# A change to a kernel

A Trainium2 kernel in raw Bass. Each change is traced through the code before it is run; then its result is given, and at the end why.

## The inputs

From the reference program:

~~~python
kernel_name = 'mk_perceiver_d2_seqx_r4_3cf217'
~~~

The reference program's inputs, by name, type and shape:

~~~text
x: float32 [128, 32, 256]
ctx_1024: float32 [128, 257, 256]
mask_BxSxS2_ik1: int32 [128, 32, 257]
L0_xattn_Wq: float32 [256, 256]
L0_xattn_bq: float32 [256]
L0_xattn_Wk: float32 [256, 256]
L0_xattn_bk: float32 [256]
L0_xattn_Wv: float32 [256, 256]
L0_xattn_bv: float32 [256]
L0_xattn_Wo: float32 [256, 256]
L0_xattn_bo: float32 [256]
L0_attn_W_in: float32 [512, 256]
L0_attn_conv_w: float32 [256, 3]
L0_attn_W_x: float32 [96, 256]
L0_attn_W_dt: float32 [256, 64]
L0_attn_b_dt: float32 [256]
L0_attn_A_log: float32 [256, 16]
L0_attn_D_param: float32 [256]
L0_attn_W_C: float32 [256, 16]
L0_attn_W_out: float32 [256, 256]
L0_ffn_w1: float32 [1024, 256]
L0_ffn_b1: float32 [1024]
L0_ffn_w2: float32 [256, 1024]
L0_ffn_b2: float32 [256]
L1_xattn_Wq: float32 [256, 256]
L1_xattn_Wk: float32 [256, 256]
L1_xattn_Wv: float32 [256, 256]
L1_xattn_Wo: float32 [256, 256]
L1_attn_w_qkv: float32 [256, 768]
L1_attn_w_proj: float32 [256, 256]
L1_attn_b_proj: float32 [256]
L1_ffn_switch_w: float32 [256, 8]
L1_ffn_switch_b: float32 [8]
L1_ffn_w1: float32 [8, 256, 1024]
L1_ffn_b1: float32 [8, 1024]
L1_ffn_w2: float32 [8, 1024, 256]
L1_ffn_b2: float32 [8, 256]
~~~

## The kernel

This version passes the check below. Parts that the changes do not touch are left out, as marked.

~~~python
from contextlib import ExitStack
import numpy as np
import concourse.bass as bass
from concourse import mybir
F32 = mybir.dt.float32
F16 = mybir.dt.float16
F8 = mybir.dt.float8e4
BF16 = mybir.dt.bfloat16
I32 = mybir.dt.int32
U32 = mybir.dt.uint32
ALU = mybir.AluOpType
ACT = mybir.ActivationFunctionType
AX = mybir.AxisListType
P = 128
D = 256
NB, T, S2 = 128, 32, 257
TOK = NB * T
NT = TOK // P
H, DH = 16, 16
GB = P // T
C = D // P
EPS = 1e-5
WS = 64.0
PS = 4096.0
BIG = 1.0e30
def wait(eng, sem, value):
    if isinstance(value, int) and value <= 0:
        return
    eng.wait_ge(sem, value)
# ... lines 30 to 51 left out
    def sb(self, name, shape, dt):
        return self.ctx.enter_context(self.nc.sbuf_tensor(f"{self.name}_{name}", shape, dt))
    def ps(self, name, shape, dt=F32):
        return self.ctx.enter_context(self.nc.psum_tensor(f"{self.name}_{name}", shape, dt))
    def sem(self, name):
        sem = self.ctx.enter_context(self.nc.semaphore(f"{self.name}_{name}"))
        self.numbers.append(sem.num)
        return sem
def wait_apart(eng, sem, value, passed):
    if isinstance(value, int) and value <= 0:
        return
    eng.wait_ge(sem, value)
    if not isinstance(value, int):
        eng.sem_inc(passed, 1)
# ... lines 66 to 126 left out
        at = bass.ds(g, 1)
        dve.tensor_scalar(out, self.xres[:, bass.ds(g * D, D)], self.norm["mean"][:, at], self.norm["rstd"][:, at],
                          ALU.subtract, ALU.mult).then_inc(self.done, 1)
def softmax_attention(nc, d, xres, con, norm):
    RG, LAST = 2, S2 - 1
    SC = 0.25 / (WS * WS)
    with ExitStack() as ctx:
        sp = Space(nc, ctx, "x0")
        sb, ps, sem = sp.sb, sp.ps, sp.sem
# ... lines 136 to 140 left out
        def parts(name, shape, turns):
# ... lines 142 to 162 stand in the diff
        oT = [sb(f"oT{n}", [P, C, GB, T], F32) for n in range(2)]
        (obp,) = parts("ob", [P, C, P], 1)
        vx_dram = nc.dram_tensor("x0_vx", (2, NB, 4, D), F16, kind="Internal").ap()
        psK, psV, psO, psM = ps("psK", [P, 512]), ps("psV", [P, 512]), ps("psO", [P, 512]), ps("psM", [P, 512])
        psS, psT = ps("psS", [P, RG * 512]), ps("psT", [P, 1024])
# ... lines 168 to 176 stand in the diff
        norm_tile = LayerNorm(sp, xres, norm)
# ... lines 178 to 187 stand in the diff
        LASTI = NT // 2 - 1
# ... lines 189 to 193 left out
        def exists(i, c, off):
            return not isinstance(i, int) or 0 <= i * 8 + c + off < NB
        def at(i, c, off):
            return i + (c + off) // 8, (c + off) % 8
        def flat(t):
            return t[:].rearrange("p a b -> p (a b)")
# ... lines 200 to 204 left out
        def _(sync):
            for t, k in ((bq, "q"), (bk, "k"), (bv, "v")):
# ... lines 207 to 213 stand in the diff
                wait_apart(sync, ctx_split, (g - 1) * GB, sync_passed)
                sync.dma_start(ctx32[gp][:], d["ctxT"][bass.ds(g, 1)].rearrange("a p j c s -> (a p) j c s")[:, :, :, 0:LAST])\
                    .then_inc(ctx_in[gp], 16)
            def load_mask(i, gp):
# ... lines 218 to 225 stand in the diff
                for r in range(3):
# ... lines 227 to 239 stand in the diff
                        load(i, gp)
                    if not (isinstance(i, int) and i * 2 + gp == 0):
                        load_mask(i, gp)
                    load_vx(i, gp)
# ... lines 244 to 250 stand in the diff
                hi, lo = ctxp[gp]
                b = g * GB + j
                wait_apart(pool, ctx_in[gp], i * 16 + 16, pool_passed)
                wait_apart(pool, v_mm, b - 7, pool_passed)
                src = ctx32[gp][:, j]
                pool.tensor_scalar(hi[:, j], src, 1.0, 1.0, ALU.mult, ALU.mult).then_inc(ctx_hi, 1)
                pool.wait_ge(ctx_hi, b + 1)
# ... lines 258 to 265 stand in the diff
                pool.wait_ge(q_lo, g + 1)
                wait(pool, s_mm, (g - 1) * GB)
                for k in range(2):
                    src = qp[k][:].rearrange("p c (j q) -> p (c j) q", q=T)
                    pool.tensor_tensor(
                        qbd[gp][k][:].rearrange("p c j h q -> p (c j) h q"),
                        src.unsqueeze(2).to_broadcast([P, C * GB, 4, T]),
                        con["mask4h"][:].unsqueeze(1).unsqueeze(3).to_broadcast([P, C * GB, 4, T]), ALU.mult)\
                        .then_inc(qbd_ready, 1)
            def own_rows(i, gp):
                g = i * 2 + gp
                wait_apart(pool, vxr_in[gp], (i + 1) * 48, pool_passed)
                wait_apart(pool, pv_mm, (g - 1) * GB, pool_passed)
                pool.tensor_tensor(vxm[gp][:], vxr[gp][:].unsqueeze(1).to_broadcast([96, GB, D]), con["vmask"][:], ALU.mult)\
                    .then_inc(vxm_ready, 1)
            def add_bo(i, gp):
                g = i * 2 + gp
# ... lines 283 to 302 stand in the diff
            spread(0, 0)
            split(0, 0, 2)
            split(0, 0, 3)
            own_rows(0, 0)
# ... lines 307 to 329 stand in the diff
                prods = [p for a, b in zip(lhs, rhs) for p in split_products(a, b)]
                for m, (a, b) in enumerate(prods):
                    last = pe.matmul(out, a, b, start=m == 0, stop=m == len(prods) - 1)
                return last
            def part(pair, f):
                return (f(pair[0]), f(pair[1]))
# ... lines 336 to 359 left out
            def output(i, gp):
                g = i * 2 + gp
                pe.wait_ge(ob_lo, g + 1)
# ... lines 363 to 369 stand in the diff
                pe.wait_ge(sx_taken, i * 8 + c + 1)
# ... lines 371 to 376 left out
            def turn_taken(i, c):
                j, g = c % 4, i * 2 + c // 4
                if c % 2 == 0 and exists(i, c, -2):
                    pe.wait_ge(px_lo, i * 4 + c // 2)
# ... lines 381 to 405 left out
            def scores(i, c):
                b, j, gp = i * 8 + c, c % GB, c // 4
# ... lines 408 to 434 stand in the diff
                                            prob[c % 2][:, h, kt * P:(kt + 1) * P], con["ident"][:])
                last.then_inc(t_mm, 1)
# ... lines 437 to 443 stand in the diff
                    for half in range(C):
                        to = (half * 2 + j % 2) * 64
                        for v, p in ((0, 0), (0, 1), (1, 0)):
                            for cg in range(4):
                                frm = (half * 2 + cg // 2) * P + cg % 2 * 64
                                last = pe.matmul(psO[32 * cg:32 * cg + 32, to:to + 64],
                                                 V[c % 4][v][:, kt, half * P + 32 * cg:half * P + 32 * cg + 32],
# ... lines 451 to 462 stand in the diff
                        for cg in range(4):
# ... lines 464 to 473 stand in the diff
            keys(0, 0)
# ... lines 475 to 477 left out
            values(0, 0)
# ... lines 479 to 488 stand in the diff
                        if c % 2 == 1:
# ... lines 490 to 501 left out
        def _(act):
            def hi_xn(i, gp):
# ... lines 504 to 506 left out
                act.activation(flat(xnp[0]), psA, ACT.Copy).then_inc(xn_hi, 1)
# ... lines 508 to 514 left out
            def hi_px(i, c):
                q = i * 4 + c // 2
                act.wait_ge(pxT_mm, q)
# ... lines 518 to 537 stand in the diff
                wait(act, s_mm, b - 3)
                for h in range(C):
                    last = act.activation(K[c % 4][0][:, h, :], psK[:, h * LAST:(h + 1) * LAST], ACT.Identity,
                                          bias=bk[:, h:h + 1])
                last.then_inc(k_hi, 1)
            def hi_v(i, c):
                b = i * 8 + c
                act.wait_ge(v_mm, b + 1)
                wait(act, pv_mm, b - 3)
                act.activation(flat(V[c % 4][0]), psV[:], ACT.Copy).then_inc(v_hi, 1)
            def extract(i, c):
                gp, jp = c // 4, c % 4 // 2
                act.wait_ge(o_full, i * 4 + (c // 2 + 1))
                act.activation(pair_of(oT[gp], jp), own_cols(0), ACT.Copy,
                               scale=con["mask2"][:, 0:1]).then_inc(o_part, 1)
            def hi_ob(i, gp):
                g = i * 2 + gp
                act.wait_ge(o_ext, (g + 1) * 2)
                wait(act, wo_mm, g)
                for h in range(C):
# ... lines 558 to 564 stand in the diff
            for h in range(C):
                last = act.activation(kxp[0][:, h, :], psK[:, h * NB:(h + 1) * NB], ACT.Identity, bias=bk[:, h:h + 1])
            last.then_inc(kx_hi, 1)
            act.wait_ge(vx_mm, 1)
            act.activation(vxp[0][:], psV[:, 0:D], ACT.Copy).then_inc(vx_hi, 1)
# ... lines 570 to 573 left out
            def body(i):
                for c in range(8):
                    j, ahead = c % 4, (i + c // 4, 1 - c // 4)
# ... lines 577 to 589 stand in the diff
                        hi_px(i, c)
# ... lines 591 to 597 left out
        def _(dve):
# ... lines 599 to 602 left out
            def lo_xn(i, gp, pairs):
                g = i * 2 + gp
                dve.wait_ge(xn_hi, g + 1)
                wait(dve, px_hi, pairs)
                dve.tensor_tensor(flat(xnp[1]), psA, flat(xnp[0]), ALU.subtract).then_inc(xn_lo, 1)
            def lo_q(i, gp):
                g = i * 2 + gp
                dve.wait_ge(q_hi, g + 1)
                for h in range(C):
                    last = dve.scalar_tensor_tensor(qp[1][:, h, :], psA[:, h * P:(h + 1) * P], bq[:, h:h + 1],
# ... lines 613 to 644 stand in the diff
                dve.scalar_tensor_tensor(px3[64:96, :], psX[64:96, :], PS, px3[64:96, :], ALU.mult, ALU.subtract)\
                    .then_inc(px_lo, 1)
            def lo_k(i, c):
                b = i * 8 + c
                dve.wait_ge(k_hi, b + 1)
                wait(dve, s_mm, b - 3)
# ... lines 651 to 654 left out
            def lo_v(i, c):
                b = i * 8 + c
                dve.wait_ge(v_hi, b + 1)
                wait(dve, pv_mm, b - 3)
                dve.tensor_tensor(flat(V[c % 4][1]), psV[:], flat(V[c % 4][0]), ALU.subtract).then_inc(v_lo, 1)
            def extract(i, c):
                q = i * 4 + c // 2
                gp, jp = c // 4, c % 4 // 2
# ... lines 663 to 670 stand in the diff
                for h in range(C):
                    last = dve.scalar_tensor_tensor(obp[1][:, h, :], oT[gp][:, h].rearrange("p j t -> p (j t)"),
                                                    bv[:, h:h + 1], obp[0][:, h, :], ALU.add, ALU.subtract)
                last.then_inc(ob_lo, 1)
            def residual(i, gp):
                g = i * 2 + gp
                dve.wait_ge(wo_mm, g + 1)
# ... lines 678 to 684 stand in the diff
            dve.tensor_tensor(lastp[1][:], last32[:], lastp[0][:], ALU.subtract).then_inc(last_lo, 1)
# ... lines 686 to 693 left out
            dve.tensor_tensor(vxp[1][:], psV[:, 0:D], vxp[0][:], ALU.subtract).then_inc(vx_lo, 1)
            dve.wait_ge(kx_lo, 1)
            for k in range(2):
                dve.tensor_tensor(kx[k][:].rearrange("p c b r -> p (c b) r"),
                                  flat(kxp[k]).unsqueeze(2).to_broadcast([P, C * NB, RG]),
                                  strip[:].unsqueeze(1).to_broadcast([P, C * NB, RG]), ALU.mult).then_inc(kx_ready, 1)
# ... lines 700 to 704 left out
            def body(i):
                for c in range(8):
# ... lines 707 to 721 stand in the diff
                        lo_q(*ahead)
# ... lines 723 to 735 left out
def sigmoid_attention(nc, d, xres, con, norm):
    RG, LAST = 2, S2 - 1
    SC = 0.25 / (WS * WS)
    with ExitStack() as ctx:
        sp = Space(nc, ctx, "x1")
        sb, ps, sem = sp.sb, sp.ps, sp.sem
# ... lines 742 to 750 left out
        kx = sb("kx", [P, C, NB], F32)
        (vxp,) = parts("vx", [P, D], 1)
        vxr = [sb(f"vxr{n}", [64, GB, D], F16) for n in range(2)]
# ... lines 754 to 758 left out
        qbd = parts("qbd", [P, C, GB, 4, T], 2)
        K, V = parts("k", [P, C, LAST], 4), parts("v", [P, 2, D], 4)
        pT = parts("pT", [P, RG, 2, C * P], 4)
        px32 = sb("px32", [64, P], F32)
        px3 = [sb(f"px3_{n}", [64, P], F16) for n in range(2)]
        oT = [sb(f"oT{n}", [P, C, GB, T], F32) for n in range(2)]
        (obp,) = parts("ob", [P, C, P], 1)
        vx_dram = nc.dram_tensor("x1_vx", (2, NB, D), F16, kind="Internal").ap()
        psK, psV, psO, psM = ps("psK", [P, 512]), ps("psV", [P, 512]), ps("psO", [P, 512]), ps("psM", [P, 512])
        psS = [ps(f"psS{n}", [P, RG * 512]) for n in range(2)]
        psA, psX = psM[:, 0:256], psM[0:64, 256:384]
        const_in, ctx_in = sem("const_in"), [sem(f"ctx_in{n}") for n in range(2)]
        vx_out, vxr_in = sem("vx_out"), [sem(f"vxr_in{n}") for n in range(2)]
        pool_passed, sync_passed = sem("pool_passed"), sem("sync_passed")
# ... lines 773 to 778 left out
        px_mm, px_sig, px_hi, px_lo = (sem(k) for k in ("px_mm", "px_sig", "px_hi", "px_lo"))
        k_mm, k_hi, k_lo, v_mm, v_hi, v_lo = (sem(k) for k in ("k_mm", "k_hi", "k_lo", "v_mm", "v_hi", "v_lo"))
        s_mm, sig_done, pt_hi, pt_lo, pv_mm = (sem(k) for k in ("s_mm", "sig_done", "pt_hi", "pt_lo", "pv_mm"))
        o_part, o_ext, ob_hi, ob_lo, wo_mm, x_done = (sem(k) for k in (
            "o_part", "o_ext", "ob_hi", "ob_lo", "wo_mm", "x_done"))
        block = ctx.enter_context(nc.Block())
        LASTI = NT // 2 - 1
# ... lines 786 to 790 left out
        def exists(i, c, off):
            return not isinstance(i, int) or 0 <= i * 8 + c + off < NB
        def at(i, c, off):
            return i + (c + off) // 8, (c + off) % 8
        def flat(t):
            return t[:].rearrange("p a b -> p (a b)")
# ... lines 797 to 832 left out
            def split(i, gp, j):
                g = i * 2 + gp
                hi, lo = ctxp[gp]
                b = g * GB + j
                wait_apart(pool, ctx_in[gp], i * 16 + 16, pool_passed)
                wait_apart(pool, v_mm, b - 7, pool_passed)
                src = ctx32[gp][:, j]
                pool.tensor_scalar(hi[:, j], src, 1.0, 1.0, ALU.mult, ALU.mult).then_inc(ctx_hi, 1)
                pool.wait_ge(ctx_hi, b + 1)
                pool.tensor_tensor(lo[:, j], src, hi[:, j], ALU.subtract).then_inc(ctx_split, 1)
# ... lines 843 to 853 left out
            def own_rows(i, gp):
                g = i * 2 + gp
                wait_apart(pool, vxr_in[gp], (i + 1) * 64, pool_passed)
                wait_apart(pool, pv_mm, (g - 1) * GB, pool_passed)
                pool.tensor_tensor(vxm[gp][:], vxr[gp][:], own_head[:].unsqueeze(1).to_broadcast([64, GB, D]), ALU.mult)\
                    .then_inc(vxm_ready, 1)
# ... lines 860 to 880 left out
            def products(out, lhs, rhs):
                prods = [p for a, b in zip(lhs, rhs) for p in split_products(a, b)]
                for m, (a, b) in enumerate(prods):
                    last = pe.matmul(out, a, b, start=m == 0, stop=m == len(prods) - 1)
                return last
            def part(pair, f):
                return (f(pair[0]), f(pair[1]))
# ... lines 888 to 1041 left out
            def hi_pT(i, c):
                b = i * 8 + c
                act.wait_ge(sig_done, b + 1)
                wait(act, pv_mm, b - 3)
                act.activation(pT[c % 4][0][:].rearrange("p r k n -> p (r k n)"), psS[c % 2][:], ACT.Copy, scale=PS)\
                    .then_inc(pt_hi, 1)
# ... lines 1048 to 1122 left out
            def lo_pT(i, c):
                b = i * 8 + c
                dve.wait_ge(pt_hi, b + 1)
                wait(dve, pv_mm, b - 3)
                dve.scalar_tensor_tensor(pT[c % 4][1][:].rearrange("p r k n -> p (r k n)"), psS[c % 2][:], PS,
                                         pT[c % 4][0][:].rearrange("p r k n -> p (r k n)"), ALU.mult, ALU.subtract)\
                    .then_inc(pt_lo, 1)
# ... lines 1130 to 1195 left out
        sb, ps, sem = sp.sb, sp.ps, sp.sem
# ... lines 1197 to 1208 left out
        const_in, wq_ready = sem("const_in"), sem("wq_ready")
# ... lines 1210 to 1214 left out
        LASTI = NI - 1
# ... lines 1216 to 1336 left out
def state_space(nc, d, xres, con, norm):
    NS, R, NQ = 16, 64, 4
    HS = NS // 2
    ST = 2 * P
# ... lines 1341 to 1344 left out
        sb, ps, sem = sp.sb, sp.ps, sp.sem
# ... lines 1346 to 1368 left out
        S = [sb(f"s{q}", [P, HS, ST], F32) for q in range(NQ)]
# ... lines 1370 to 1375 left out
        psS = [ps(f"psS{n}", [P, 512]) for n in range(2)]
        const_in, rate_exp, rate_ready, zeroed = sem("const_in"), sem("rate_exp"), sem("rate_ready"), sem("zeroed")
# ... lines 1378 to 1384 left out
        sync_passed = sem("sync_passed")
        a_done, bx_done, scan_done, s_mm = sem("a_done"), sem("bx_done"), sem("scan_done"), sem("s_mm")
# ... lines 1387 to 1389 left out
        LASTI = NST // U - 1
# ... lines 1391 to 1395 left out
        def exists(i, c, off):
            return not isinstance(i, int) or 0 <= U * i + c + off < NST
        def flat(t):
            return t[:].rearrange("p c t -> p (c t)")
# ... lines 1400 to 1441 left out
            def products(out, lhs, rhs):
                prods = [p for a, b in zip(lhs, rhs) for p in split_products(a, b)]
                for m, (a, b) in enumerate(prods):
                    last = pe.matmul(out, a, b, start=m == 0, stop=m == len(prods) - 1)
                return last
            def part(pair, f):
                return (f(pair[0]), f(pair[1]))
# ... lines 1449 to 1740 left out
def self_attention(nc, d, xres, con, norm):
    ST, NST = 2 * P, NT // 2
    U, V4 = 4, H // 4
    SC = 0.25 / (WS * WS)
    with ExitStack() as ctx:
        sp = Space(nc, ctx, "a1")
        sb, ps, sem = sp.sb, sp.ps, sp.sem
# ... lines 1748 to 1755 left out
        qp, K = parts("q", [P, C, ST], 2), parts("k", [P, C, ST], 2)
        vp = parts("vp", [P, 2 * D], 2)
        V = parts("v", [P, GB, 2 * D], U)
        qbd = parts("qbd", [P, C, 2 * GB, 4, T], 2)
        prob = [sb(f"prob{n}", [P, V4 * GB, T], F32) for n in range(2)]
        mx, sm, rs = ([sb(f"{k}{n}", [P, V4 * GB], F32) for n in range(2)] for k in ("mx", "sm", "rs"))
        (pT,) = parts("pT", [P, V4, 4 * T], 1)
        o = sb("o", [P, C * GB, T], F32)
        (obp,) = parts("ob", [P, C, P], 1)
        psXV, psQK, psT, psY = (ps(k, [P, 512]) for k in ("psXV", "psQK", "psT", "psY"))
        psS, psO = ps("psS", [P, 2, 512]), ps("psO", [P, 1024])
        const_in = sem("const_in")
# ... lines 1768 to 1772 left out
        s_mm, s_add, s_max, s_sub, exp_done = (sem(k) for k in ("s_mm", "s_add", "s_max", "s_sub", "exp_done"))
        s_sum, r_ready, p_norm, t_mm, pt_hi, pt_lo = (sem(k) for k in ("s_sum", "r_ready", "p_norm", "t_mm", "pt_hi", "pt_lo"))
        pv_mm, o_part, o_ext, ob_hi, ob_lo = (sem(k) for k in ("pv_mm", "o_part", "o_ext", "ob_hi", "ob_lo"))
        y_mm, b_added, x_done = sem("y_mm"), sem("b_added"), sem("x_done")
        block = ctx.enter_context(nc.Block())
        LASTI = NST // U - 1
# ... lines 1779 to 1783 left out
        def exists(i, c, off, per=2):
            return not isinstance(i, int) or 0 <= per * U * i + c + off < per * NST
        def flat(t):
            return t.rearrange("p a b -> p (a b)")
# ... lines 1788 to 1795 left out
            def spread(i, c, k, h):
                n = i * U + c
                pool.wait_ge(q_lo, n + 1)
                wait(pool, s_mm, (n - 1) * 2)
                pool.tensor_tensor(
                    qbd[c % 2][k][:, h], qp[c % 2][k][:, h, :].rearrange("p (j q) -> p j q", q=T).unsqueeze(2)
                    .to_broadcast([P, 2 * GB, 4, T]),
                    con["mask4h"][:].unsqueeze(1).unsqueeze(3).to_broadcast([P, 2 * GB, 4, T]), ALU.mult)\
                    .then_inc(qbd_ready, 1)
# ... lines 1805 to 1842 left out
            def products(out, lhs, rhs):
                prods = [p for a, b in zip(lhs, rhs) for p in split_products(a, b)]
                for m, (a, b) in enumerate(prods):
                    last = pe.matmul(out, a, b, start=m == 0, stop=m == len(prods) - 1)
                return last
            def part(pair, f):
                return (f(pair[0]), f(pair[1]))
# ... lines 1850 to 1893 left out
            def transposes(i, c):
                g = i * 2 * U + c
                pe.wait_ge(p_norm, g + 1)
                wait(pe, pt_lo, g)
                for v in range(V4):
                    last = pe.transpose(psT[:, v * P:(v + 1) * P], prob[c % 2][:, v * GB:(v + 1) * GB, :]
                                        .rearrange("p j k -> p (j k)"), con["ident"][:])
                last.then_inc(t_mm, 1)
# ... lines 1902 to 1967 left out
            def hi_pT(i, c):
                g = i * 2 * U + c
                act.wait_ge(t_mm, g + 1)
                wait(act, pv_mm, g)
                act.activation(flat(pT[0][:]), psT[:], ACT.Copy, scale=PS).then_inc(pt_hi, 1)
# ... lines 1973 to 2055 left out
            def lo_pT(i, c):
                g = i * 2 * U + c
                dve.wait_ge(pt_hi, g + 1)
                dve.scalar_tensor_tensor(flat(pT[1][:]), psT[:], PS, flat(pT[0][:]), ALU.mult, ALU.subtract)\
                    .then_inc(pt_lo, 1)
# ... lines 2061 to 2106 left out
def experts(nc, d, xres, con, norm, out):
    E, F = 8, 1024
    FC = F // P
# ... lines 2110 to 2115 left out
        sb = sp.sb
# ... lines 2117 to 2129 left out
        sb, ps, sem = sp.sb, sp.ps, sp.sem
# ... lines 2131 to 2149 left out
        psL, psR = ps("psL", [P, 512]), ps("psR", [P, 512])
        const_in, pad_ready, pad_out = sem("const_in"), sem("pad_ready"), sem("pad_out")
# ... lines 2152 to 2157 left out
        passed, pool_passed, x_copied, meta_copied = sem("passed"), sem("pool_passed"), sem("x_copied"), sem("meta_copied")
        placed = [sem(f"placed{n}") for n in range(U)]
        block = ctx.enter_context(nc.Block())
        LASTI = ROUNDS - 1
# ... lines 2162 to 2344 left out
def expert_tiles(nc, con, W, b1, b2, owner, rows_dram, out):
    SLOTS, PIECE, FC, U = owner.shape[1], 2048, 8, 8
# ... lines 2347 to 2349 left out
        sb, ps, sem = sp.sb, sp.ps, sp.sem
# ... lines 2351 to 2355 left out
        bias = [sb(f"bias{n}", [P, FC], F32) for n in range(2)]
# ... lines 2357 to 2365 left out
        passed, pool_passed, act_passed, pe_passed, dve_passed = (sem(k) for k in (
            "passed", "pool_passed", "act_passed", "pe_passed", "dve_passed"))
        block = ctx.enter_context(nc.Block())
        LASTI = (SLOTS + U - 1) // U - 1
# ... lines 2370 to 2374 left out
        def exists(i, c, off):
            return not isinstance(i, int) or 0 <= i * U + c + off < SLOTS
        def at(i, c, off):
            return i + (c + off) // U, (c + off) % U
# ... lines 2379 to 2579 left out
def constants():
    p = np.arange(P)
    mask2 = ((p[:, None] % 32) // DH == np.arange(2)[None, :]).astype(np.float32)
    mask4 = ((p[:, None] % 64) // DH == np.arange(4)[None, :]).astype(np.float32)
    r = np.arange(96) % 32
# ... lines 2585 to 2591 stand in the diff
    head_sum = np.ascontiguousarray(own_head.astype(np.float32).T.reshape(C, P, 64).transpose(1, 0, 2))
    pos = np.arange(T, dtype=np.float32) * np.float32((1.0 + np.sqrt(5.0)) / 2.0) % np.float32(1.0)
    phi = np.log(np.exp(-np.abs(pos[:, None] - pos[None, :])) + np.float32(1e-8)).astype(np.float32)
    slots, tiles = (TOK + 8 * (P - 1)) // P, np.arange(NT + 1)
    router = {"rt_tri": (p[:, None] < p[None, :]).astype(np.float32), "rt_ones": np.ones((P, P), np.float32),
              "rt_desc": np.tile(8.0 - np.arange(8), (P, 1)).astype(np.float32),
              "rt_slot": np.tile(np.arange(slots), (P, 1)).astype(np.float32),
              "rt_tokid": (tiles[None, :] * P + p[:, None]).astype(np.int32)}
    return {**router, **strips, "x1_own_head": own_head, "x1_head_sum": head_sum, "con_mask4h": mask4.astype(np.float16), "con_row4": (p[:, None] // T == np.arange(GB)[None, :]).astype(np.float32),
            "con_phi": np.tile(phi, (P // T, 1)),
# ... lines 2602 to 2639 left out
~~~

## The check

Each version is built for the chip and then run in the instruction-level simulator with its race detector on. The run must end, and the outputs must be finite and agree with the reference within bounds. A version can fail by a data race, a semaphore race, a deadlock, NaN or inf, wrong values, a read of memory that it has not written, or a refusal by the build. The simulator fills memory that was never written with NaN and refuses most reads of bytes that still belong to an earlier tile.

## Change 1, to the kernel above

~~~diff
--- before.py
+++ after.py
@@ -142,21 +142,22 @@
             return [(sb(f"{name}h{n}", shape, F16), sb(f"{name}l{n}", shape, F16)) for n in range(turns)]
         ctx32 = [sb(f"ctx32_{n}", [P, GB, C, LAST], F32) for n in range(2)]
         ctxp = parts("ctx", [P, GB, C, LAST], 2)
-        mraw = sb("mraw", [P, GB, S2], I32)
-        masked = [sb(f"masked{n}", [P, GB, S2], F32) for n in range(2)]
+        mraw = sb("mraw", [96, GB, S2], I32)
+        masked = [sb(f"masked{n}", [96, GB, S2], BF16) for n in range(2)]
         last32 = sb("last32", [P, C, NB], F32)
         (lastp,), (kxp,), (kx,) = parts("last", [P, C, NB], 1), parts("kxp", [P, C, NB], 1), parts("kx", [P, C, NB, RG], 1)
         (vxp,) = parts("vx", [P, D], 1)
         vxr = [sb(f"vxr{n}", [96, D], F16) for n in range(2)]
         vxm = [sb(f"vxm{n}", [96, GB, D], F16) for n in range(2)]
-        strip, head_rows, token = sb("strip", [P, RG], F16), sb("head_rows", [P, 64], F32), sb("token", [P, T], F32)
+        strip, token, token4 = sb("strip", [P, RG], F16), sb("token", [P, T], F32), sb("token4", [96, P], BF16)
+        ones2, last_ones = sb("ones2", [P, 2, 32], F16), sb("last_ones", [96, GB, 4, 2, 32], F16)
         xn = sb("xn", [P, D], F32)
         (xnp,), (qp,) = parts("xn", [P, C, P], 1), parts("q", [P, C, P], 1)
         qbd = parts("qbd", [P, C, GB, 4, T], 2)
         K, V = parts("k", [P, C, LAST], 4), parts("v", [P, 2, D], 4)
-        prob = [sb(f"prob{n}", [P, 4, S2], F32) for n in range(2)]
-        low, sm, rs = ([sb(f"{k}{n}", [P, 4], F32) for n in range(2)] for k in ("low", "sm", "rs"))
-        rsel = [sb(f"rsel{n}", [P, 2, 4, T], F32) for n in range(2)]
+        prob = [sb(f"prob{n}", [P, 4, LAST], F32) for n in range(2)]
+        mx, top, nm, dx = ([sb(f"{k}{n}", [P, 4], F32) for n in range(2)] for k in ("mx", "top", "nm", "dx"))
+        rs = sb("rs", [P, C, 2, T], F32)
         pT = parts("pT", [P, 2, 512], 2)
         px = [sb(f"px{n}", [P, 96], F32) for n in range(2)]
         px3 = sb("px3", [96, P], F16)
@@ -168,9 +169,10 @@
         psA, psX, psSx = psM[:, 0:256], psM[0:96, 256:384], psM[:, 384:400]
         psR = psO[:, 256:384]
         const_in, bias_ready, zeroed = sem("const_in"), sem("bias_ready"), sem("zeroed")
+        token_ready = sem("token_ready")
         ctx_in, mask_in, mask_used = [sem(f"ctx_in{n}") for n in range(2)], sem("mask_in"), sem("mask_used")
         vx_out, vxr_in = sem("vx_out"), [sem(f"vxr_in{n}") for n in range(2)]
-        pool_passed, sync_passed, dve_passed = sem("pool_passed"), sem("sync_passed"), sem("dve_passed")
+        pool_passed, sync_passed = sem("pool_passed"), sem("sync_passed")
         last_hi, last_lo, kx_mm, kx_hi, kx_lo, kx_ready, vx_mm, vx_hi, vx_lo = (sem(k) for k in (
             "last_hi", "last_lo", "kx_mm", "kx_hi", "kx_lo", "kx_ready", "vx_mm", "vx_hi", "vx_lo"))
         ctx_hi, ctx_split, vxm_ready = sem("ctx_hi"), sem("ctx_split"), sem("vxm_ready")
@@ -178,10 +180,10 @@
         xnT_mm, xn_hi, xn_lo = sem("xnT_mm"), sem("xn_hi"), sem("xn_lo")
         q_mm, q_hi, q_lo, qbd_ready = (sem(k) for k in ("q_mm", "q_hi", "q_lo", "qbd_ready"))
         k_mm, k_hi, k_lo, v_mm, v_hi, v_lo = (sem(k) for k in ("k_mm", "k_hi", "k_lo", "v_mm", "v_hi", "v_lo"))
-        s_mm, sx_taken, s_max, exp_done, r_ready, r_spread = (sem(k) for k in (
-            "s_mm", "sx_taken", "s_max", "exp_done", "r_ready", "r_spread"))
+        s_mm, s_max, top_ready, sx_taken, nm_ready, exp_done, r_ready = (sem(k) for k in (
+            "s_mm", "s_max", "top_ready", "sx_taken", "nm_ready", "exp_done", "r_ready"))
         t_mm, pt_hi, pt_lo, pv_mm = sem("t_mm"), sem("pt_hi"), sem("pt_lo"), sem("pv_mm")
-        px_put, pxT_mm, px_hi, px_lo = sem("px_put"), sem("pxT_mm"), sem("px_hi"), sem("px_lo")
+        px_exp, pxT_mm, px_hi, px_lo = sem("px_exp"), sem("pxT_mm"), sem("px_hi"), sem("px_lo")
         o_full, o_part, o_sum, o_ext, ob_hi, ob_lo, wo_mm, bo_added, x_done = (sem(k) for k in (
             "o_full", "o_part", "o_sum", "o_ext", "ob_hi", "ob_lo", "wo_mm", "bo_added", "x_done"))
         block = ctx.enter_context(nc.Block())
@@ -207,7 +209,7 @@
                 sync.dma_start(t[:], d[pre + "b" + k]).then_inc(const_in, 16)
             sync.dma_start(last32[:], d["ctxLast"]).then_inc(const_in, 16)
             sync.dma_start(bo[:], d[pre + "bo"].rearrange("(a n) -> a n", a=1).to_broadcast([P, D])).then_inc(const_in, 16)
-            for t, k in ((strip, "strip"), (head_rows, "head_rows"), (token, "token")):
+            for t, k in ((strip, "strip"), (ones2, "ones2"), (last_ones, "last_ones"), (token, "token")):
                 sync.dma_start(t[:], d["x0_" + k]).then_inc(const_in, 16)
             def load(i, gp):
                 g = i * 2 + gp
@@ -218,8 +220,8 @@
                 g = i * 2 + gp
                 wait_apart(sync, mask_used, g, sync_passed)
                 src = d["mask"][bass.ds(g * GB, GB)].rearrange("j q k -> q j k")
-                for h in range(4):
-                    sync.dma_start(mraw[32 * h:32 * h + 32], src).then_inc(mask_in, 16)
+                for r in range(RG):
+                    sync.dma_start(mraw[64 * r:64 * r + 32], src).then_inc(mask_in, 16)
             def load_vx(i, gp):
                 g = i * 2 + gp
                 wait_apart(sync, vxm_ready, g - 1, sync_passed)
@@ -227,13 +229,14 @@
                     src = vx_dram[r % 2:r % 2 + 1, bass.ds(g * GB, GB)].rearrange("a j h n -> (a j h) n")
                     sync.dma_start(vxr[gp][32 * r:32 * r + 16], src).then_inc(vxr_in[gp], 16)
             load(0, 0)
+            sync.wait_ge(zeroed, 5)
             load_mask(0, 0)
             load(0, 1)
             sync.wait_ge(vx_lo, 1)
             for k in range(2):
                 sync.dma_start(vx_dram[k], vxp[k][:].unsqueeze(1).to_broadcast([P, 4, D])).then_inc(vx_out, 16)
             sync.wait_ge(vx_out, 32)
-            sync.wait_ge(zeroed, 4)
+            sync.wait_ge(zeroed, 5)
             def body(i):
                 for gp in range(2):
                     if not (isinstance(i, int) and i == 0):
@@ -244,7 +247,7 @@
             run(sync, body)
         @block.gpsimd
         def _(pool):
-            for t in (*px, *vxr):
+            for t in (*px, *vxr, mraw):
                 pool.memset(t[:], 0.0).then_inc(zeroed, 1)
             def split(i, gp, j):
                 g = i * 2 + gp
@@ -258,8 +261,8 @@
                 pool.tensor_tensor(lo[:, j], src, hi[:, j], ALU.subtract).then_inc(ctx_split, 1)
             def to_add(i, gp):
                 g = i * 2 + gp
-                wait_apart(pool, mask_in, (g + 1) * 64, pool_passed)
-                wait_apart(pool, s_max, (g - 1) * 4 * GB, pool_passed)
+                wait_apart(pool, mask_in, (g + 1) * 32, pool_passed)
+                wait_apart(pool, s_mm, (g - 1) * GB, pool_passed)
                 pool.tensor_scalar(masked[gp][:], mraw[:], 0.0, -BIG, ALU.is_gt, ALU.mult).then_inc(mask_used, 1)
             def spread(i, gp):
                 g = i * 2 + gp
@@ -283,20 +286,10 @@
                 wait_apart(pool, norm_tile.done, g + 1, pool_passed)
                 row = xres[:, bass.ds(g * D, D)]
                 pool.tensor_tensor(row, row, bo[:], ALU.add).then_inc(bo_added, 1)
-            def put_last(i, c):
-                b, j = i * 8 + c, c % GB
-                wait_apart(pool, exp_done, b * 4 + 4, pool_passed)
-                wait_apart(pool, pxT_mm, i * 4 + (c // 2 - 1), pool_passed)
-                dst = px[j // 2][:].rearrange("p (r z) -> p r z", r=3)[:, :, 4 * j:4 * j + 4]
-                pool.tensor_copy(dst, prob[c % 2][:, :, LAST].unsqueeze(1).to_broadcast([P, 3, 4])).then_inc(px_put, 1)
-            def spread_sums(i, c):
-                b, pair = i * 8 + c, c // 2 % 2
-                pool.wait_ge(r_ready, b + 1)
-                wait(pool, o_full, i * 4 + (c // 2 - 1))
-                pool.tensor_tensor(rsel[pair][:, c % 2], rs[c % 2][:].unsqueeze(2).to_broadcast([P, 4, T]),
-                                   token[:].unsqueeze(1).to_broadcast([P, 4, T]), ALU.mult).then_inc(r_spread, 1)
-            pool.wait_ge(zeroed, 4)
-            pool.wait_ge(const_in, 128)
+            pool.wait_ge(zeroed, 5)
+            pool.wait_ge(const_in, 144)
+            pool.tensor_copy(token4[:].rearrange("p (h t) -> p h t", t=T), token[0:96, :].unsqueeze(1).to_broadcast([96, 4, T]))\
+                .then_inc(token_ready, 1)
             split(0, 0, 0)
             split(0, 0, 1)
             to_add(0, 0)
@@ -307,23 +300,17 @@
             def body(i):
                 for c in range(8):
                     j, after = c % 4, (i + c // 4, 1 - c // 4)
-                    if exists(i, c, -1):
-                        put_last(*at(i, c, -1))
-                        spread_sums(*at(i, c, -1))
                     if j == 0:
                         add_bo(i, c // 4)
-                    if not exists(i, c - j, 4):
-                        continue
-                    split(*after, j)
-                    if j == 1:
-                        to_add(*after)
-                    if j == 2:
-                        spread(*after)
-                    if j == 3:
-                        own_rows(*after)
+                    if exists(i, c - j, 4):
+                        split(*after, j)
+                        if j == 1:
+                            to_add(*after)
+                        if j == 2:
+                            spread(*after)
+                        if j == 3:
+                            own_rows(*after)
             run(pool, body)
-            put_last(LASTI, 7)
-            spread_sums(LASTI, 7)
         @block.tensor
         def _(pe):
             def products(out, lhs, rhs):
@@ -363,7 +350,7 @@
                 products(psA, [part(obp, lambda o: o[:, c, :]) for c in range(C)],
                          [part(W["o"], lambda w: w[:, c, :]) for c in range(C)]).then_inc(wo_mm, 1)
             def turn_last(i, c):
-                pe.wait_ge(px_put, i * 8 + c)
+                pe.wait_ge(px_exp, i * 8 + c)
                 pe.transpose(psX, px[(c % GB) // 2 - 1][:], con["ident"][:]).then_inc(pxT_mm, 1)
             def turn(i, c):
                 j, ahead = c % 4, (i + c // 4, 1 - c // 4)
@@ -408,27 +395,40 @@
                 if j == 0:
                     pe.wait_ge(qbd_ready, i * 4 + 2 * (gp + 1))
                 pe.wait_ge(k_lo, b + 1)
-                wait(pe, s_max, b * 4)
+                wait(pe, exp_done, b * 4)
+                if j == 0:
+                    pe.wait_ge(mask_used, i * 2 + (gp + 1))
+                for r in range(RG):
+                    rows = slice(64 * r, 64 * r + 32)
+                    pe.matmul(psS[:, r * 512:(r + 1) * 512].rearrange("p (c k) -> p c k", c=C), token4[rows, :],
+                              masked[gp][rows, j, 0:LAST].unsqueeze(1).to_broadcast([T, C, LAST]), start=True, stop=False,
+                              skip_group_check=True)
                 for half in range(C):
                     for m, (q, k) in enumerate(((0, 0), (0, 1), (1, 0))):
                         for r in range(RG):
                             rows = slice(64 * r, 64 * r + 64)
                             to = r * 512 + half * LAST
                             pe.matmul(psS[:, to:to + LAST], qbd[gp][q][rows, half, j].rearrange("p h q -> p (h q)"),
-                                      K[c % 4][k][rows, half, :], start=m == 0, stop=m == 2)
+                                      K[c % 4][k][rows, half, :], start=False, stop=m == 2,
+                                      skip_group_check=True)
                 if exists(i, c, -1):
                     turn_taken(*at(i, c, -1))
                 elif isinstance(i, int):
                     pe.wait_ge(kx_ready, 2)
+                    pe.wait_ge(token_ready, 1)
+                pe.matmul(psSx[:, j * 4:j * 4 + 4], token4[0:T, :], masked[gp][0:T, j, LAST:S2].to_broadcast([T, 4]),
+                          start=True, stop=False, skip_group_check=True)
                 for half in range(C):
-                    last = products(psSx[:, j * 4 + half * 2:j * 4 + half * 2 + 2],
-                                    [part(qbd[gp], lambda q: q[:, half, j].rearrange("p h q -> p (h q)"))],
-                                    [part(kx, lambda k: k[:, half, bass.ds(b, 1), :].rearrange("p b r -> p (b r)"))])
+                    for q, k in ((0, 0), (0, 1), (1, 0)):
+                        last = pe.matmul(psSx[:, j * 4 + half * 2:j * 4 + half * 2 + 2],
+                                         qbd[gp][q][:, half, j].rearrange("p h q -> p (h q)"),
+                                         kx[k][:, half, bass.ds(b, 1), :].rearrange("p b r -> p (b r)"),
+                                         start=False, stop=(q, k) == (1, 0), skip_group_check=True)
                 last.then_inc(s_mm, 1)
             def transposes(i, c):
                 b = i * 8 + c
                 pe.wait_ge(exp_done, b * 4 + 4)
-                wait(pe, pt_lo, b * 2)
+                wait(pe, pt_lo, b)
                 for kt in range(2):
                     for h in range(4):
                         last = pe.transpose(psT[:, kt * 512 + h * P:kt * 512 + (h + 1) * P],
@@ -437,7 +437,7 @@
             def attend(i, c):
                 b, j, gp = i * 8 + c, c % GB, c // 4
                 pe.wait_ge(v_lo, b + 1)
-                pe.wait_ge(pt_lo, b * 2 + 2)
+                pe.wait_ge(pt_lo, b + 1)
                 if j % 2 == 0:
                     wait(pe, o_ext, i * 4 + c // 2)
                 for kt in range(2):
@@ -451,12 +451,18 @@
                                                  pT[c % 2][p][:, kt, frm:frm + 64],
                                                  start=j % 2 == 0 and kt == 0 and half == 0 and (v, p) == (0, 0), stop=False,
                                                  skip_group_check=True)
+                        for p in range(2):
+                            for h2 in range(2):
+                                for cg in range(4):
+                                    frm = (half * 2 + cg // 2) * P + cg % 2 * 64 + h2 * T
+                                    last = pe.matmul(psR[32 * cg:32 * cg + 32, to // 2:to // 2 + T], ones2[:, h2, :],
+                                                     pT[c % 2][p][:, kt, frm:frm + T], start=False, stop=False,
+                                                     skip_group_check=True)
                 last.then_inc(pv_mm, 1)
             def attend_last(i, c):
                 b, j0, gp = i * 8 + c, c % GB - 1, c // 4
                 pe.wait_ge(px_lo, i * 4 + (c // 2 + 1))
                 pe.wait_ge(vxm_ready, i * 2 + (gp + 1))
-                pe.wait_ge(r_spread, b + 1)
                 for j in (j0, j0 + 1):
                     for half in range(C):
                         to = (half * 2 + j % 2) * 64
@@ -464,10 +470,12 @@
                             pe.matmul(psO[32 * cg:32 * cg + 32, to:to + 64],
                                       vxm[gp][:, j, half * P + 32 * cg:half * P + 32 * cg + 32],
                                       px3[:, cg % 2 * 64:cg % 2 * 64 + 64], start=False, stop=True, skip_group_check=True)
-                for r in range(RG):
-                    last = pe.matmul(psR[64 * r:64 * r + 64].rearrange("p (c j t) -> p c j t", c=C, t=T), head_rows[:],
-                                     rsel[j0 // 2][:].rearrange("p j (c r) t -> p r c j t", c=C)[:, r],
-                                     start=True, stop=True, skip_group_check=True)
+                        for h2 in range(2):
+                            for cg in range(4):
+                                last = pe.matmul(psR[32 * cg:32 * cg + 32, to // 2:to // 2 + T],
+                                                 last_ones[:, j, half * 2 + cg // 2, h2, :],
+                                                 px3[:, cg % 2 * 64 + h2 * T:cg % 2 * 64 + h2 * T + T], start=False, stop=True,
+                                                 skip_group_check=True)
                 last.then_inc(o_full, 1)
             last_keys()
             xnT(0, 0)
@@ -479,10 +487,10 @@
             def body(i):
                 for c in range(8):
                     scores(i, c)
+                    if exists(i, c, -1):
+                        transposes(*at(i, c, -1))
                     if exists(i, c, 2):
                         keys(*at(i, c, 2))
-                    if exists(i, c, -1):
-                        transposes(*at(i, c, -1))
                     turn(i, c)
                     if exists(i, c, -2):
                         attend(*at(i, c, -2))
@@ -518,20 +526,25 @@
                 wait(act, o_full, q - 1)
                 act.activation(px3[:], psX, ACT.Copy, scale=PS).then_inc(px_hi, 1)
             def probs(i, c):
-                b = i * 8 + c
+                b, n = i * 8 + c, c % 2
+                act.wait_ge(top_ready, b + 1)
+                wait(act, exp_done, b * 4 - 4)
+                act.activation(nm[n][:], top[n][:], ACT.Copy, scale=-SC).then_inc(nm_ready, 1)
+                act.wait_ge(nm_ready, b + 1)
+                wait(act, t_mm, b - 1)
                 for h in range(4):
-                    act.wait_ge(s_max, b * 4 + h + 1)
-                    if h == 0:
-                        wait(act, r_ready, b - 1)
-                    act.activation(prob[c % 2][:, h, :], prob[c % 2][:, h, :], ACT.Exp, bias=low[c % 2][:, h:h + 1],
-                                   scale=-1.0, accum_out=sm[c % 2][:, h:h + 1]).then_inc(exp_done, 1)
+                    to = (h % 2) * 512 + (h // 2) * LAST
+                    act.activation(prob[n][:, h, 0:LAST], psS[:, to:to + LAST], ACT.Exp, bias=nm[n][:, h:h + 1],
+                                   scale=SC).then_inc(exp_done, 1)
+                act.wait_ge(sx_taken, b + 1)
+                wait(act, pxT_mm, i * 4 + (c // 2 - 1))
+                dst = px[c % GB // 2][:].rearrange("p (r z) -> p r z", r=3)[:, :, 4 * (c % GB):4 * (c % GB) + 4]
+                act.activation(dst, dx[n][:].unsqueeze(1).to_broadcast([P, 3, 4]), ACT.Exp, scale=SC).then_inc(px_exp, 1)
             def hi_pT(i, c):
                 b = i * 8 + c
                 act.wait_ge(t_mm, b + 1)
                 wait(act, pv_mm, b - 1)
-                for kt in range(2):
-                    act.activation(pT[c % 2][0][:, kt, :], psT[:, kt * 512:(kt + 1) * 512], ACT.Copy, scale=PS)\
-                        .then_inc(pt_hi, 1)
+                act.activation(flat(pT[c % 2][0]), psT[:], ACT.Copy, scale=PS).then_inc(pt_hi, 1)
             def hi_k(i, c):
                 b = i * 8 + c
                 act.wait_ge(k_mm, b + 1)
@@ -558,7 +571,7 @@
                     last = act.activation(obp[0][:, h, :], oT[gp][:, h].rearrange("p j t -> p (j t)"), ACT.Identity,
                                           bias=bv[:, h:h + 1])
                 last.then_inc(ob_hi, 1)
-            act.wait_ge(const_in, 128)
+            act.wait_ge(const_in, 144)
             act.activation(lastp[0][:], last32[:], ACT.Copy).then_inc(last_hi, 1)
             act.wait_ge(bias_ready, 3)
             act.wait_ge(kx_mm, 1)
@@ -577,13 +590,13 @@
                     if c % 2 == 0 and exists(i, c, -4):
                         extract(*at(i, c, -4))
                     hi_v(i, c)
+                    if exists(i, c, -1):
+                        hi_pT(*at(i, c, -1))
                     probs(i, c)
                     if j == 2 and exists(i, c, -6):
                         hi_ob(i - (1 - c // 4), 1 - c // 4)
                     if exists(i, c, 2):
                         hi_k(*at(i, c, 2))
-                    if exists(i, c, -1):
-                        hi_pT(*at(i, c, -1))
                     if j < 2 and exists(i, c - j, 4):
                         (hi_xn, hi_q)[j](*ahead)
                     if c % 2 == 0 and exists(i, c, -2):
@@ -613,32 +626,22 @@
                                                     qp[0][:, h, :], ALU.add, ALU.subtract)
                 last.then_inc(q_lo, 1)
             def softmax_max(i, c):
-                b, n, j, gp = i * 8 + c, c % 2, c % GB, c // 4
-                wait_apart(dve, s_mm, b + 1, dve_passed)
-                if j == 0:
-                    wait_apart(dve, mask_used, i * 2 + (gp + 1), dve_passed)
-                wait_apart(dve, px_put, b - 1, dve_passed)
-                wait(dve, t_mm, b - 1)
-                dve.tensor_scalar(prob[n][:, :, LAST], psSx[:, 4 * j:4 * j + 4], masked[gp][:, j, LAST:S2], -SC,
-                                  ALU.add, ALU.mult).then_inc(sx_taken, 1)
-                wait_apart(dve, sx_taken, b + 1, dve_passed)
-                for h in range(4):
-                    to = (h % 2) * 512 + (h // 2) * LAST
-                    dve.tensor_tensor_reduce(prob[n][:, h, 0:LAST], psS[:, to:to + LAST], masked[gp][:, j, 0:LAST],
-                                             -SC, prob[n][:, h, LAST:S2], ALU.add, ALU.min, low[n][:, h:h + 1]).then_inc(s_max, 1)
-            def recip(i, c):
-                b, n = i * 8 + c, c % 2
-                dve.wait_ge(exp_done, b * 4 + 4)
-                wait(dve, r_spread, b - 1)
-                dve.reciprocal(rs[n][:], sm[n][:]).then_inc(r_ready, 1)
+                b, n, j = i * 8 + c, c % 2, c % GB
+                dve.wait_ge(s_mm, b + 1)
+                dve.tensor_reduce(mx[n][:].rearrange("p (c r) -> p r c", c=C), psS[:].rearrange("p (r c k) -> p r c k", r=RG, c=C),
+                                  AX.X, ALU.max).then_inc(s_max, 1)
+                dve.wait_ge(s_max, b + 1)
+                wait(dve, nm_ready, b - 1)
+                dve.tensor_tensor(top[n][:], psSx[:, 4 * j:4 * j + 4], mx[n][:], ALU.max).then_inc(top_ready, 1)
+                dve.wait_ge(top_ready, b + 1)
+                wait(dve, px_exp, b - 1)
+                dve.tensor_tensor(dx[n][:], psSx[:, 4 * j:4 * j + 4], top[n][:], ALU.subtract).then_inc(sx_taken, 1)
             def lo_pT(i, c):
                 b = i * 8 + c
-                for kt in range(2):
-                    dve.wait_ge(pt_hi, b * 2 + (kt + 1))
-                    if kt == 0:
-                        wait(dve, pv_mm, b - 1)
-                    dve.scalar_tensor_tensor(pT[c % 2][1][:, kt, :], psT[:, kt * 512:(kt + 1) * 512], PS,
-                                             pT[c % 2][0][:, kt, :], ALU.mult, ALU.subtract).then_inc(pt_lo, 1)
+                dve.wait_ge(pt_hi, b + 1)
+                wait(dve, pv_mm, b - 1)
+                dve.scalar_tensor_tensor(flat(pT[c % 2][1]), psT[:], PS, flat(pT[c % 2][0]), ALU.mult, ALU.subtract)\
+                    .then_inc(pt_lo, 1)
             def lo_px(i, c):
                 q = i * 4 + c // 2
                 dve.wait_ge(px_hi, q)
@@ -663,8 +666,10 @@
                 dst = pair_of(oT[gp], jp)
                 dve.wait_ge(o_part, q + 1)
                 dve.scalar_tensor_tensor(dst, own_cols(1), con["mask2"][:, 1:2], dst, ALU.mult, ALU.add).then_inc(o_sum, 1)
+                dve.reciprocal(rs[:], psR.rearrange("p (c j t) -> p c j t", c=C, t=T)).then_inc(r_ready, 1)
                 dve.wait_ge(o_sum, q + 1)
-                dve.tensor_tensor(dst, psR.rearrange("p (c j t) -> p c j t", c=C, t=T), dst, ALU.mult).then_inc(o_ext, 1)
+                dve.wait_ge(r_ready, q + 1)
+                dve.tensor_tensor(dst, rs[:], dst, ALU.mult).then_inc(o_ext, 1)
             def lo_ob(i, gp):
                 g = i * 2 + gp
                 dve.wait_ge(ob_hi, g + 1)
@@ -678,7 +683,7 @@
                 dve.wait_ge(bo_added, g + 1)
                 row = xres[:, bass.ds(g * D, D)]
                 dve.scalar_tensor_tensor(row, psA, 1.0 / (WS * WS), row, ALU.mult, ALU.add).then_inc(x_done, 1)
-            dve.wait_ge(const_in, 128)
+            dve.wait_ge(const_in, 144)
             for t in (bq, bk, bv):
                 dve.tensor_scalar(t[:], t[:], WS, None, ALU.mult).then_inc(bias_ready, 1)
             dve.wait_ge(last_hi, 1)
@@ -707,15 +712,14 @@
                     j, ahead = c % 4, (i + c // 4, 1 - c // 4)
                     if c % 2 == 0 and exists(i, c, -4):
                         extract(*at(i, c, -4))
+                    softmax_max(i, c)
                     lo_v(i, c)
-                    softmax_max(i, c)
+                    if exists(i, c, -1):
+                        lo_pT(*at(i, c, -1))
                     if j == 2 and exists(i, c, -6):
                         lo_ob(i - (1 - c // 4), 1 - c // 4)
                     if exists(i, c, 2):
                         lo_k(*at(i, c, 2))
-                    recip(i, c)
-                    if exists(i, c, -1):
-                        lo_pT(*at(i, c, -1))
                     if j == 0 and exists(i, c - j, 4):
                         lo_xn(*ahead, i * 4 + c // 2)
                     if j == 1 and exists(i, c - j, 4):
@@ -2585,7 +2589,12 @@
     vmask = ((r[:, None, None] < 16) & (r[:, None, None] // 4 == np.arange(GB)[None, :, None])
              & (r[:, None, None] % 4 == np.arange(D)[None, None, :] // 64)).astype(np.float16)
     strips = {"x0_strip": (p[:, None] // 64 == np.arange(2)[None, :]).astype(np.float16),
-              "x0_head_rows": ((p[:, None] // T == np.arange(64)[None, :] // DH) / PS).astype(np.float32),
+              "x0_ones2": np.tile((np.arange(32)[None, :] // DH == np.arange(2)[:, None]).astype(np.float16), (P, 1, 1)),
+              "x0_last_ones": ((r[:, None, None, None, None] < 16) & (np.arange(96)[:, None, None, None, None] // 32 != 1)
+                               & (r[:, None, None, None, None] // 4 == np.arange(GB)[None, :, None, None, None])
+                               & (r[:, None, None, None, None] % 4 == np.arange(4)[None, None, :, None, None])
+                               & (np.arange(32)[None, None, None, None, :] // DH == np.arange(2)[None, None, None, :, None]))
+              .astype(np.float16),
               "x0_token": (p[:, None] % T == np.arange(T)[None, :]).astype(np.float32)}
     row, col = np.arange(64), np.arange(D)
     own_head = ((row[:, None] < 48) & (row[:, None] % 16 == col[None, :] // DH)).astype(np.float16)
~~~

### Trace

1. Hunks in order.
- Buffers: `mraw`/`masked` go to 96 partitions (`masked` BF16). `token4`, `ones2`, `last_ones`, `mx/top/nm/dx` and one `rs` are new. `low`, `sm`, `rsel`, `head_rows` go.
- Semaphores: `token_ready`, `top_ready`, `nm_ready`, `px_exp` are new. `r_spread`, `px_put`, `dve_passed` go.
- Sync: nine constants, two mask DMAs per group, `zeroed` 5.
- Pool: `mraw` memset, new `to_add` waits, `token4` copy. `put_last` and `spread_sums` are removed.
- PE: mask matmuls into psS and psSx, `transposes` before `keys`, psR sums in `attend` and `attend_last`.
- ACT: `probs` makes nm, four exps and px; `hi_pT` is one instruction and moves earlier.
- DVE: `softmax_max` becomes max, top, dx; `recip` goes; `extract` takes the reciprocal.
- Constants: `x0_ones2`, `x0_last_ones`.

2. Counts. Constants: bq, bk, bv, last32, bo, strip, ones2, last_ones, token = 9, and 9·16 = 144, as waited. Memsets: 2 px + 2 vxr + 1 mraw = 5. Mask: 2 DMAs give 32 per group, `(g + 1) * 32`. The next mask load waits `mask_used` g, so two groups never share the count in flight. All agree.

3. Is `token4` written before PE reads it? The first mask matmul in `scores(0,0)` precedes `pe.wait_ge(token_ready, 1)`. Before it stands `pe.wait_ge(mask_used, 1)`, raised by `to_add(0,0)`, which follows the copy on Pool. The Trainium skill's GPSIMD page says each Q7 core starts N+1 only after its share of N, and completion needs all eight cores. Every share of the copy is therefore complete by then.

4. Mask arithmetic. `token4[q, h*32+t]` is 1 where q%32 = t, so out row (h,t) receives `masked[t,k]`. Rows 0–31 and 64–95 both hold the mask. The output is 2·256 = 512 columns, one bank per r. Both operands are BF16, and -1e30 fits. `start=True` clears the bank and the score products accumulate with `start=False`. SC is 2^-14, so even an all-masked row cancels exactly. The psSx `start=True` clears psM's bits, but its group opens and finishes with no other group between, and psA and psX are held by `turn_taken`.

5. psR sums. In `attend` at even j, kt=0, half=0, (v,p)=(0,0), each cg matmul has `start=True`; per the Trainium skill's PSUM page that clears the whole bank in that quadrant, psR included. The first psR matmul into each block of columns follows and overwrites; later ones on that block add. Columns `to // 2` are (half·2+j%2)·32, four blocks of 32 in 128. `ones2` picks m//16 = h2, the head owned by that row. `last_ones` picks k%32//4 = j, k%4 = h, blocks 0 and 2, that is hi plus lo of px. PS sits in both numerator and denominator, so the ratio is correct.

6. DVE and ACT reuse. `mx` output "p r c" matches h = 2c+r. `top[n]` waits `nm_ready` b-1, `dx[n]` waits `px_exp` b-1, `nm[n]` waits `exp_done` 4b-4, `prob[n]` waits `t_mm` b-1: each covers turn b-2. `px` at pair q waits `pxT_mm` q-1, covering pair q-2. psS is reused after `exp_done` 4b, and DVE's max precedes the exps through `top_ready`. `sx_taken` is raised on dx, the last psSx reader. `extract` waits both `o_sum` and `r_ready` before using `rs`.

7. Does the new order lock? Trip b: PE scores(b) needs `exp_done` 4b from ACT trip b-1. transposes(b-1) needs `pt_lo` b-1 from DVE trip b-2's or b-1's work. ACT `hi_pT(b-1)` needs `t_mm` b and `pv_mm` b-2, the latter from PE trip b-1. DVE `softmax_max(b)` needs only scores(b) and ACT trip b-2. Correction on `pt_lo` b-1: it counts lo_pT(0..b-2), the last done in DVE trip b-1. No cycle appears.

8. Which waits left with the Pool blocks? `spread_sums` held `pool.wait_ge(r_ready, b + 1)` and `wait(pool, o_full, i * 4 + (c // 2 - 1))`, and `put_last` held exp_done and pxT_mm waits. Remaining Pool writes in the loop body are ctxp, masked, qbd, vxm and xres. `masked[gp]` waits `s_mm` (g-1)·4, after the last score matmul of g-2: covered. `qbd` has the same count: covered.

9. `vxm[gp]`: its readers are in `attend_last`, `vxm[gp][:, j, ...]`, whose completion is `o_full`. Its writer `own_rows` waits only `pv_mm, (g - 1) * GB` on that side. `pv_mm` is raised on the last matmul of `attend`, not of `attend_last`. Take g=2, buffer vxm[0]: the wait is `pv_mm` ≥ 4, met when attend(3) completes. `attend_last` for tokens 2 and 3 reads vxm[0] and raises `o_full` to 2. It needs both tokens' psO started by `attend`, since its matmuls are `start=False`; the printed order has `attend(*at(i, c, -2))` first, followed by an `if c % 2 == 1:` line whose body is left out.

10. Was that gap closed in the old version? Old Pool trip 7 ran `spread_sums` for b=6 before `own_rows(1,0)`: wait `o_full` ≥ 3-1 = 2, exactly the missing order. It is deleted.

11. Does another Pool wait before `own_rows(1,0)` carry it? `spread` waits `q_lo` 3, from DVE `lo_q` in trip 5. DVE's extract of pair 1, which follows `o_full` 2 through `o_part` 2, is in trip 6, and ACT `hi_px` waits `o_full` 2 in trip 6. `s_mm` 4 and `v_mm` 4 (b=11, minus 7) concern earlier PE work. `mask_in` follows `mask_used`, `ctx_in` follows `ctx_split`, `vxr_in` follows `vxm_ready` 1; `add_bo(0,1)` waits `norm_tile.done` 2 for an earlier group. None follows `o_full` 2. A middle group gives the same: g=10 waits `pv_mm` 36, while the readers end at `o_full` 18, previously awaited in trip 39. The last, g=31, waits `pv_mm` 120 against `o_full` 60.

12. Weighing. Counts, masks, sums and legality hold, and no cycle is found. The remaining fault is an unordered Pool write of `vxm[gp]` against PE reads in `attend_last` two groups earlier. It is present from g=2 onward in the dependency graph, whatever the timing. The forecast is that the race detector reports this SBUF write against the matmul reads.

Verdict before the run: it fails with a data race (chance of passing: 14 in 100).

### Result

The version failed with a data race.

~~~text
RaceCondition: Single-core race (core 0)
WRITE(x0_vxm0) without proper synchronization with prior op READ(x0_vxm0) which is PE instruction #893, but this WRITE is only synchronized with PE instructions through #892.
Prior Instruction I-1741 :  PE Matmult wait:S[x0_vxm_ready]>=1 out=[dt.float32@x0_psO_set:[[512, 32], [1, 64]]] in=[dt.float16@x0_px3_set:[[128, 96], [1, 64]], dt.float16@x0_vxm0_set+512:[[1024, 96], [1, 32]]] start_tensor_calc=False stop_tensor_calc=True tile_size=(128, 32) tile_position=(0, 0) 
Current Instruction I-549 :  PL TensorTensor wait:S[x0_pv_mm]>=4 out=[dt.float16@x0_vxm0_set:[[1024, 96], [1, 1024]]] in=[dt.float16@x0_vxr0_set:[[256, 96], [0, 4], [1, 256]], dt.float16@all_vmask_set:[[1024, 96], [1, 1024]]] op=AluOpType.mult  update:S[x0_vxm_ready]++1
  Fil
~~~

## Trying a fix

Step 9 found this fault, and steps 10 and 11 hold. The message's x0_pv_mm >= 4 is own_rows at g=2, synchronized only through PE #892; the unordered read, #893, takes x0_vxm0+512, so j=2 in attend_last. Only o_full >= 2 covers the pair; the message is cut after "Fil".

~~~diff
--- before.py
+++ after.py
@@ -279,5 +279,5 @@
                 g = i * 2 + gp
                 wait_apart(pool, vxr_in[gp], (i + 1) * 48, pool_passed)
-                wait_apart(pool, pv_mm, (g - 1) * GB, pool_passed)
+                wait_apart(pool, o_full, (g - 1) * 2, pool_passed)
                 pool.tensor_tensor(vxm[gp][:], vxr[gp][:].unsqueeze(1).to_broadcast([96, GB, D]), con["vmask"][:], ALU.mult)\
                     .then_inc(vxm_ready, 1)
~~~

Each group raises `o_full` twice, so `(g - 1) * 2` covers every reader of `vxm[gp]` through group g-2. The number of `pool_passed` increments stays the same. The removed `spread_sums` wait demanded the same count just before `own_rows`, and Pool has by then issued the splits that PE needs to reach it, so a deadlock is unlikely. The main risk is a second race or a value error that this report hid, since left-out lines remain unseen. Chance of passing: 85 in 100.

The patched version passed the check.

The run confirms that the `o_full` wait closes the race and leaves no reported deadlock or wrong value; the patched version was not run on a chip. It cures the fault: `own_rows` loses only an overlap with `attend_last`, which was the race. "Only o_full >= 2 covers the pair" is too strong: `extract` on ACT does `act.wait_ge(o_full, i * 4 + (c // 2 + 1))` before it raises `o_part`, so `o_part` ≥ 2 covers it too. No other printed place needs mending.

## Why change 1 failed

A wait orders only the work up to the increment that it counts, a rule the message shows. `pv_mm` is raised before the reads of `attend_last`, so the wait in `own_rows` does not cover them. The kernel before the change had that order through Pool's queue: the deleted `spread_sums` waited for `o_full` ahead of `own_rows`. The Trainium skill's overview calls unsynchronised access to the same memory a real hazard, so a chip could feed the rows of the group two later into the sums (not run).

The trace in hindsight. The forecast was right. Steps 9 and 10 decided it, and both hold. Step 11's values recount: `pv_mm` 36 against `o_full` 18 at g=10, 120 against 60 at g=31. Step 9 left open where `attend_last` is called, since the body after `if c % 2 == 1:` is left out; #893 directly after #892 settles that for tokens 2 and 3. Step 4 leaned on `turn_taken`, partly left out. The pass of the patched version answers, for the simulator, the questions of steps 3 to 7: the `token4` order, mask start flags, psR sums, buffer reuse and the absence of a lock.

To carry over. When a change deletes a block from an engine's queue, list each wait it held and check whether a later instruction on that queue relied on it. For a reused buffer, check that the awaited count comes after the last reader, either directly or through a chain of other waits.
